# Per-head bookkeeping of the pipelined attention block: query/key tile, score-maximum tile and far-bias tile looked up by head

A Trainium2 kernel in Tile, reviewed for correctness before it was run.

## The reference

~~~python
import numpy as np
import jax
import jax.numpy as jnp
def _softmax(x, axis=-1):
    return jax.nn.softmax(x, axis=axis)
def _gelu(x):
    return jax.nn.gelu(x, approximate=True)
def _silu(x):
    return jax.nn.silu(x)
def _sigmoid(x):
    return jax.nn.sigmoid(x)
def _layernorm(x, axis=-1, eps=1e-05):
    m = jnp.mean(x, axis=axis, keepdims=True)
    v = jnp.var(x, axis=axis, keepdims=True)
    return (x - m) / jnp.sqrt(v + eps)
def _scatter_add(tgt, idx, src, axis=0):
    return tgt.at[idx].add(src)
def _segment_sum(src, seg, n):
    return jax.ops.segment_sum(src, seg, n)
kernel_name = 'mk_macaron_d1_jaxref_r4_93890f'
def setup_inputs(seed: int=0):
    np.random.seed(seed)
    _w = jnp.asarray
    def _L0_attn_setup():
        import math
        import jax, jax.numpy as jnp
        import numpy as np
        D_HIDDEN = 256
        NB_HEADS = 16
        NUM_BUCKETS = 32
        MAX_DISTANCE = 128
        B, L = (2, 256)
        def _relative_position_bucket(relative_position, num_buckets=NUM_BUCKETS, max_distance=MAX_DISTANCE):
            n = -relative_position
            num_buckets = num_buckets // 2
            ret = (n < 0).astype(jnp.int32) * num_buckets
            n = jnp.abs(n)
            max_exact = num_buckets // 2
            is_small = n < max_exact
            val_if_large = max_exact + (jnp.log(jnp.maximum(n, 1).astype(jnp.float32) / max_exact) / math.log(max_distance / max_exact) * (num_buckets - max_exact)).astype(jnp.int32)
            val_if_large = jnp.minimum(val_if_large, num_buckets - 1)
            return ret + jnp.where(is_small, n, val_if_large)
        def layer_normalize(p):
            mean = jnp.mean(p, axis=-1, keepdims=True)
            st_dev = jnp.sqrt(jnp.mean((p - mean) ** 2, axis=-1, keepdims=True))
            return (p - mean) / st_dev
        def _encoder_block(x, Wq, bq, Wk, bk, Wv, bv, Wo, bo, rel_bias, W1, b1, W2, b2):
            d_batch, q_len, d = x.shape
            d_head = d // NB_HEADS
            q = x @ Wq.T + bq
            k = x @ Wk.T + bk
            v = x @ Wv.T + bv
            qm = q.reshape(d_batch * NB_HEADS, q_len, d_head)
            km = k.reshape(d_batch * NB_HEADS, q_len, d_head)
            vm = v.reshape(d_batch * NB_HEADS, q_len, d_head)
            att = jnp.einsum('nqd,nkd->nqk', qm, km)
            att = jax.nn.softmax(att, axis=-1)
            rel_pos = jnp.arange(q_len)[:, None] - jnp.arange(q_len)[None, :]
            buckets = _relative_position_bucket(rel_pos)
            single = rel_bias[buckets]
            batch_pos = jnp.transpose(jnp.tile(single, (1, 1, d_batch)), (2, 0, 1))
            att_out = jnp.einsum('nqk,nkd->nqd', att + batch_pos, vm)
            att_out = att_out.reshape(d_batch, q_len, d) @ Wo.T + bo
            att_block = layer_normalize(att_out + x)
            ff = (att_block @ W1.T + b1) @ W2.T + b2
            return layer_normalize(ff + att_block)
        key = jax.random.key(seed)
        ks = jax.random.split(key, 16)
        s = 1.0 / math.sqrt(D_HIDDEN)
        return {'x': jax.random.normal(ks[0], (B, L, D_HIDDEN), jnp.float32), 'Wq': jax.random.normal(ks[1], (D_HIDDEN, D_HIDDEN), jnp.float32) * s, 'bq': jax.random.normal(ks[2], (D_HIDDEN,), jnp.float32) * s, 'Wk': jax.random.normal(ks[3], (D_HIDDEN, D_HIDDEN), jnp.float32) * s, 'bk': jax.random.normal(ks[4], (D_HIDDEN,), jnp.float32) * s, 'Wv': jax.random.normal(ks[5], (D_HIDDEN, D_HIDDEN), jnp.float32) * s, 'bv': jax.random.normal(ks[6], (D_HIDDEN,), jnp.float32) * s, 'Wo': jax.random.normal(ks[7], (D_HIDDEN, D_HIDDEN), jnp.float32) * s, 'bo': jax.random.normal(ks[8], (D_HIDDEN,), jnp.float32) * s, 'rel_bias': jax.random.normal(ks[9], (NUM_BUCKETS, NB_HEADS), jnp.float32) * 0.02, 'W1': jax.random.normal(ks[10], (D_HIDDEN, D_HIDDEN), jnp.float32) * s, 'b1': jax.random.normal(ks[11], (D_HIDDEN,), jnp.float32) * s, 'W2': jax.random.normal(ks[12], (D_HIDDEN, D_HIDDEN), jnp.float32) * s, 'b2': jax.random.normal(ks[13], (D_HIDDEN,), jnp.float32) * s}
    _L0_attn_in = _L0_attn_setup()
    def _L0_ffn_setup():
        import jax, jax.numpy as jnp
        import numpy as np
        LATENT = 256
        LEAF_W = 64
        DEPTH = 4
        N_LEAVES = 2 ** DEPTH
        N_NODES = 2 ** DEPTH - 1
        B, S = (4, 512)
        def _fff_params(key, prefix):
            ks = jax.random.split(key, 4)
            d, h, l, n = (LATENT, LEAF_W, N_LEAVES, N_NODES)
            s_in = 1.0 / np.sqrt(d).astype(np.float32)
            s_h = 1.0 / np.sqrt(h).astype(np.float32)
            return {f'{prefix}_node_w': jax.random.normal(ks[0], (n, d), jnp.float32) * s_in, f'{prefix}_node_b': jax.random.normal(ks[1], (n,), jnp.float32) * s_in, f'{prefix}_w1': jax.random.normal(ks[2], (l, d, h), jnp.float32) * s_in, f'{prefix}_b1': jnp.zeros((l, h), jnp.float32), f'{prefix}_w2': jax.random.normal(ks[3], (l, h, d), jnp.float32) * s_h, f'{prefix}_b2': jnp.zeros((l, d), jnp.float32)}
        def _fff(x, node_w, node_b, w1, b1, w2, b2):
            Bx, Sx, D = x.shape
            xf = x.reshape(-1, D)
            N = xf.shape[0]
            cur = jnp.zeros((N,), jnp.int32)
            for _ in range(DEPTH):
                pw = node_w[cur]
                score = jnp.einsum('nd,nd->n', xf, pw) + node_b[cur]
                cur = 2 * cur + 1 + (score >= 0).astype(jnp.int32)
            leaf = cur - N_NODES
            sel = jax.nn.one_hot(leaf, N_LEAVES, dtype=xf.dtype)
            hidden_all = jax.nn.relu(jnp.einsum('nd,ldh->lnh', xf, w1) + b1[:, None, :])
            hidden = hidden_all * sel.T[:, :, None]
            out = jnp.einsum('lnh,lho->no', hidden, w2) + sel @ b2
            return out.reshape(Bx, Sx, D)
        key = jax.random.key(seed)
        kx, kq, kk, kv = jax.random.split(key, 4)
        inp = {'x': jax.random.normal(kx, (B, S, LATENT), jnp.float32)}
        inp.update(_fff_params(kq, 'q'))
        inp.update(_fff_params(kk, 'k'))
        inp.update(_fff_params(kv, 'v'))
        return inp
    _L0_ffn_in = _L0_ffn_setup()
    _d = {'L0_attn_x': _L0_attn_in['x'], 'L0_attn_Wq': _L0_attn_in['Wq'], 'L0_attn_bq': _L0_attn_in['bq'], 'L0_attn_Wk': _L0_attn_in['Wk'], 'L0_attn_bk': _L0_attn_in['bk'], 'L0_attn_Wv': _L0_attn_in['Wv'], 'L0_attn_bv': _L0_attn_in['bv'], 'L0_attn_Wo': _L0_attn_in['Wo'], 'L0_attn_bo': _L0_attn_in['bo'], 'L0_attn_rel_bias': _L0_attn_in['rel_bias'], 'L0_attn_W1': _L0_attn_in['W1'], 'L0_attn_b1': _L0_attn_in['b1'], 'L0_attn_W2': _L0_attn_in['W2'], 'L0_attn_b2': _L0_attn_in['b2'], 'L0_ffn_q_node_w': _L0_ffn_in['q_node_w'], 'L0_ffn_q_node_b': _L0_ffn_in['q_node_b'], 'L0_ffn_q_w1': _L0_ffn_in['q_w1'], 'L0_ffn_q_b1': _L0_ffn_in['q_b1'], 'L0_ffn_q_w2': _L0_ffn_in['q_w2'], 'L0_ffn_q_b2': _L0_ffn_in['q_b2'], 'L0_ffn_k_node_w': _L0_ffn_in['k_node_w'], 'L0_ffn_k_node_b': _L0_ffn_in['k_node_b'], 'L0_ffn_k_w1': _L0_ffn_in['k_w1'], 'L0_ffn_k_b1': _L0_ffn_in['k_b1'], 'L0_ffn_k_w2': _L0_ffn_in['k_w2'], 'L0_ffn_k_b2': _L0_ffn_in['k_b2'], 'L0_ffn_v_node_w': _L0_ffn_in['v_node_w'], 'L0_ffn_v_node_b': _L0_ffn_in['v_node_b'], 'L0_ffn_v_w1': _L0_ffn_in['v_w1'], 'L0_ffn_v_b1': _L0_ffn_in['v_b1'], 'L0_ffn_v_w2': _L0_ffn_in['v_w2'], 'L0_ffn_v_b2': _L0_ffn_in['v_b2']}
    _x0 = _d['L0_attn_x']
    _d['L0_attn_x'] = jax.random.normal(jax.random.fold_in(jax.random.key(seed), 1), (2, 2048, 256), dtype=_x0.dtype)
    del _x0
    return _d
def reference(L0_attn_x, L0_attn_Wq, L0_attn_bq, L0_attn_Wk, L0_attn_bk, L0_attn_Wv, L0_attn_bv, L0_attn_Wo, L0_attn_bo, L0_attn_rel_bias, L0_attn_W1, L0_attn_b1, L0_attn_W2, L0_attn_b2, L0_ffn_q_node_w, L0_ffn_q_node_b, L0_ffn_q_w1, L0_ffn_q_b1, L0_ffn_q_w2, L0_ffn_q_b2, L0_ffn_k_node_w, L0_ffn_k_node_b, L0_ffn_k_w1, L0_ffn_k_b1, L0_ffn_k_w2, L0_ffn_k_b2, L0_ffn_v_node_w, L0_ffn_v_node_b, L0_ffn_v_w1, L0_ffn_v_b1, L0_ffn_v_w2, L0_ffn_v_b2):
    def _L0_attn_ref(x, Wq, bq, Wk, bk, Wv, bv, Wo, bo, rel_bias, W1, b1, W2, b2):
        import math
        import jax, jax.numpy as jnp
        import numpy as np
        D_HIDDEN = 256
        NB_HEADS = 16
        NUM_BUCKETS = 32
        MAX_DISTANCE = 128
        B, L = (2, 256)
        def _relative_position_bucket(relative_position, num_buckets=NUM_BUCKETS, max_distance=MAX_DISTANCE):
            n = -relative_position
            num_buckets = num_buckets // 2
            ret = (n < 0).astype(jnp.int32) * num_buckets
            n = jnp.abs(n)
            max_exact = num_buckets // 2
            is_small = n < max_exact
            val_if_large = max_exact + (jnp.log(jnp.maximum(n, 1).astype(jnp.float32) / max_exact) / math.log(max_distance / max_exact) * (num_buckets - max_exact)).astype(jnp.int32)
            val_if_large = jnp.minimum(val_if_large, num_buckets - 1)
            return ret + jnp.where(is_small, n, val_if_large)
        def layer_normalize(p):
            mean = jnp.mean(p, axis=-1, keepdims=True)
            st_dev = jnp.sqrt(jnp.mean((p - mean) ** 2, axis=-1, keepdims=True))
            return (p - mean) / st_dev
        def _encoder_block(x, Wq, bq, Wk, bk, Wv, bv, Wo, bo, rel_bias, W1, b1, W2, b2):
            d_batch, q_len, d = x.shape
            d_head = d // NB_HEADS
            q = x @ Wq.T + bq
            k = x @ Wk.T + bk
            v = x @ Wv.T + bv
            qm = q.reshape(d_batch * NB_HEADS, q_len, d_head)
            km = k.reshape(d_batch * NB_HEADS, q_len, d_head)
            vm = v.reshape(d_batch * NB_HEADS, q_len, d_head)
            att = jnp.einsum('nqd,nkd->nqk', qm, km)
            att = jax.nn.softmax(att, axis=-1)
            rel_pos = jnp.arange(q_len)[:, None] - jnp.arange(q_len)[None, :]
            buckets = _relative_position_bucket(rel_pos)
            single = rel_bias[buckets]
            batch_pos = jnp.transpose(jnp.tile(single, (1, 1, d_batch)), (2, 0, 1))
            att_out = jnp.einsum('nqk,nkd->nqd', att + batch_pos, vm)
            att_out = att_out.reshape(d_batch, q_len, d) @ Wo.T + bo
            att_block = layer_normalize(att_out + x)
            ff = (att_block @ W1.T + b1) @ W2.T + b2
            return layer_normalize(ff + att_block)
        return _encoder_block(x, Wq, bq, Wk, bk, Wv, bv, Wo, bo, rel_bias, W1, b1, W2, b2)
    def _L0_ffn_ref(x, q_node_w, q_node_b, q_w1, q_b1, q_w2, q_b2, k_node_w, k_node_b, k_w1, k_b1, k_w2, k_b2, v_node_w, v_node_b, v_w1, v_b1, v_w2, v_b2):
        import jax, jax.numpy as jnp
        import numpy as np
        LATENT = 256
        LEAF_W = 64
        DEPTH = 4
        N_LEAVES = 2 ** DEPTH
        N_NODES = 2 ** DEPTH - 1
        B, S = (4, 512)
        def _fff_params(key, prefix):
            ks = jax.random.split(key, 4)
            d, h, l, n = (LATENT, LEAF_W, N_LEAVES, N_NODES)
            s_in = 1.0 / np.sqrt(d).astype(np.float32)
            s_h = 1.0 / np.sqrt(h).astype(np.float32)
            return {f'{prefix}_node_w': jax.random.normal(ks[0], (n, d), jnp.float32) * s_in, f'{prefix}_node_b': jax.random.normal(ks[1], (n,), jnp.float32) * s_in, f'{prefix}_w1': jax.random.normal(ks[2], (l, d, h), jnp.float32) * s_in, f'{prefix}_b1': jnp.zeros((l, h), jnp.float32), f'{prefix}_w2': jax.random.normal(ks[3], (l, h, d), jnp.float32) * s_h, f'{prefix}_b2': jnp.zeros((l, d), jnp.float32)}
        def _fff(x, node_w, node_b, w1, b1, w2, b2):
            Bx, Sx, D = x.shape
            xf = x.reshape(-1, D)
            N = xf.shape[0]
            cur = jnp.zeros((N,), jnp.int32)
            for _ in range(DEPTH):
                pw = node_w[cur]
                score = jnp.einsum('nd,nd->n', xf, pw) + node_b[cur]
                cur = 2 * cur + 1 + (score >= 0).astype(jnp.int32)
            leaf = cur - N_NODES
            sel = jax.nn.one_hot(leaf, N_LEAVES, dtype=xf.dtype)
            hidden_all = jax.nn.relu(jnp.einsum('nd,ldh->lnh', xf, w1) + b1[:, None, :])
            hidden = hidden_all * sel.T[:, :, None]
            out = jnp.einsum('lnh,lho->no', hidden, w2) + sel @ b2
            return out.reshape(Bx, Sx, D)
        q = _fff(x, q_node_w, q_node_b, q_w1, q_b1, q_w2, q_b2)
        k = _fff(x, k_node_w, k_node_b, k_w1, k_b1, k_w2, k_b2)
        v = _fff(x, v_node_w, v_node_b, v_w1, v_b1, v_w2, v_b2)
        scale = 1.0 / np.sqrt(LATENT).astype(np.float32)
        attn = jax.nn.softmax(jnp.einsum('bqd,bkd->bqk', q, k) * scale, axis=-1)
        return jnp.einsum('bqk,bkd->bqd', attn, v)
    x = L0_attn_x
    x = x + 0.5 * _L0_ffn_ref(_layernorm(x, axis=-1), L0_ffn_q_node_w, L0_ffn_q_node_b, L0_ffn_q_w1, L0_ffn_q_b1, L0_ffn_q_w2, L0_ffn_q_b2, L0_ffn_k_node_w, L0_ffn_k_node_b, L0_ffn_k_w1, L0_ffn_k_b1, L0_ffn_k_w2, L0_ffn_k_b2, L0_ffn_v_node_w, L0_ffn_v_node_b, L0_ffn_v_w1, L0_ffn_v_b1, L0_ffn_v_w2, L0_ffn_v_b2)
    x = x + _L0_attn_ref(_layernorm(x, axis=-1), L0_attn_Wq, L0_attn_bq, L0_attn_Wk, L0_attn_bk, L0_attn_Wv, L0_attn_bv, L0_attn_Wo, L0_attn_bo, L0_attn_rel_bias, L0_attn_W1, L0_attn_b1, L0_attn_W2, L0_attn_b2)
    x = x + 0.5 * _L0_ffn_ref(_layernorm(x, axis=-1), L0_ffn_q_node_w, L0_ffn_q_node_b, L0_ffn_q_w1, L0_ffn_q_b1, L0_ffn_q_w2, L0_ffn_q_b2, L0_ffn_k_node_w, L0_ffn_k_node_b, L0_ffn_k_w1, L0_ffn_k_b1, L0_ffn_k_w2, L0_ffn_k_b2, L0_ffn_v_node_w, L0_ffn_v_node_b, L0_ffn_v_w1, L0_ffn_v_b1, L0_ffn_v_w2, L0_ffn_v_b2)
    return x
_drawn_inputs = setup_inputs
def setup_inputs(seed=0):
    import zlib
    import numpy as np
    out = dict(_drawn_inputs(seed))
    spreads = {'L0_ffn_q_b1': (0.0, 0.8),
     'L0_ffn_q_b2': (0.0, 0.8),
     'L0_ffn_k_b1': (0.0, 0.8),
     'L0_ffn_k_b2': (0.0, 0.8),
     'L0_ffn_v_b1': (0.0, 0.439),
     'L0_ffn_v_b2': (0.0, 0.294)}
    factors = {'L0_ffn_q_node_w': 8.0,
     'L0_ffn_q_node_b': 8.0,
     'L0_ffn_q_w1': 8.0,
     'L0_ffn_q_w2': 8.0,
     'L0_ffn_k_node_w': 8.0,
     'L0_ffn_k_node_b': 8.0,
     'L0_ffn_k_w1': 8.0,
     'L0_ffn_k_w2': 8.0,
     'L0_ffn_v_node_b': 3.33}
    for name, (base, spread) in spreads.items():
        noise = np.random.default_rng([zlib.crc32(name.encode()), seed]).standard_normal(out[name].shape)
        drawn = base * np.exp(spread * noise) if base else spread * noise
        out[name] = jnp.asarray(drawn.astype(out[name].dtype))
    for name, factor in factors.items():
        out[name] = (out[name] * factor).astype(out[name].dtype)
    return out
~~~

## The kernel before

This version read memory that it had not written, or went out of bounds:

~~~text
RuntimeError: Attempt to read data for sbuf tensor mx_8871 (id: 1315) accessed memory that's partially uninitialized
~~~

~~~python
from contextlib import ExitStack
import numpy as np
import concourse.bass as bass
from concourse import mybir
F32 = mybir.dt.float32
F32R = mybir.dt.float32r
BF = mybir.dt.bfloat16
U32 = mybir.dt.uint32
AF = mybir.ActivationFunctionType
ALU = mybir.AluOpType
AX = mybir.AxisListType
DRAM = bass.MemoryType.DRAM
PSUM = bass.MemoryType.PSUM
P = 128
S = 2048
D = 256
NB = 16
NF = 3
NL = 16
NN = 15
NT = 31
NOV = NT - NL
SL = NT * P
WC = 388
VA = 17
FK, FV, FQ = 0, 1, 2
class Net:
    def __init__(self, tc, ctx, I, out):
        self.tc, self.nc, self.I, self.out = tc, tc.nc, I, out
        pool = lambda n, b, **k: ctx.enter_context(tc.tile_pool(name=n, bufs=b, **k))
        self.const = pool("const", 1)
        self.sb = pool("sb", 2)
        self.ps = pool("ps", 2, space=PSUM)
        self.dr = pool("dr", 1, space=DRAM)
        self.setup()
    def at(self, t):
        self.tc.cur_priority = int(t)
    def big(self, name):
        return self.sb.tile([P, 4368], F32, name=name, tag="big", bufs=4)
    def psT(self, name="psT", tag="T"):
        return self.ps.tile([P, 512], F32, name=name, tag=tag, bufs={"T": 2, "acc": 1, "bg": 1}[tag])
    def setup(self):
        nc, I, c = self.nc, self.I, self.const
        def load(name, shape, src, eng=None):
            t = c.tile(shape, F32, name=name)
            (eng or nc.sync).dma_start(t, src)
            return t
        self.ident = load("ident", [P, P], I["ident"])
        self.nwT = load("nwT", [P, 2, NF * NN], I["node_wT"].rearrange("(c p) n -> p c n", p=P))
        nb = load("nb", [P, NF * NN], I["node_b"].broadcast_to((P, NF * NN)))
        self.nnb = c.tile([P, NF * NN], F32, name="nnb")
        nc.vector.tensor_scalar(self.nnb, nb, -1.0, None, ALU.mult)
        self.iot = load("iot", [P, 64], I["iot"])
        tri32 = load("tri32", [P, P], I["tri"])
        self.tri = c.tile([P, P], BF, name="trib")
        nc.vector.tensor_copy(self.tri, tri32)
        self.onesb = c.tile([P, P], BF, name="onesb")
        nc.vector.memset(self.onesb, 1.0)
        self.mhalf = c.tile([P, 16], F32, name="mhalf")
        nc.vector.memset(self.mhalf, -0.5)
        self.hid = []
        for k in range(4):
            h = c.tile([P, P], F32, name=f"hid{k}")
            nc.vector.memset(h[64:65, :], 1.0)
            self.hid.append(h)
        self.hidn = 0
        zero = self.sb.tile([P, D], F32, name="zero", tag="row", bufs=12)
        nc.vector.memset(zero, 0.0)
        self.XS, self.YS = [], [[], []]
        for f in range(NF):
            x = self.dr.tile([SL, D], F32, name=f"xs{f}")
            nc.scalar.dma_start(
                x.rearrange("(a p) d -> p a d", p=P), zero[:, None, :].broadcast_to((P, NT, D))
            )
            self.XS.append(x)
            for b in range(2):
                self.YS[b].append(self.dr.tile([SL, D], F32, name=f"ys{b}{f}"))
        self.st = [dict() for _ in range(2)]
    def late_setup(self):
        nc, I, c = self.nc, self.I, self.const
        def load(name, shape, src):
            t = c.tile(shape, F32, name=name)
            nc.sync.dma_start(t, src)
            return t
        ch = "(c p) n -> p c n"
        self.WqT = load("WqT", [P, 2, D], I["WqT"].rearrange(ch, p=P))
        self.WkT = load("WkT", [P, 2, D], I["WkT"].rearrange(ch, p=P))
        self.WvT = load("WvT", [P, 2, D], I["WvT"].rearrange(ch, p=P))
        self.WoT = load("WoT", [P, 2, D], I["WoT"].rearrange(ch, p=P))
        self.bqk = load("bqk", [P, 2, 2], I["bqk"].rearrange("w (c p) -> p w c", p=P))
        self.bv = load("bv", [P, D], I["bv"].broadcast_to((P, D)))
        self.bo = load("bo", [P, D], I["bo"].broadcast_to((P, D)))
        self.b12 = load("b2", [P, D], I["b2"].broadcast_to((P, D)))
        self.rb = load("rb", [P, 2, 16], I["rb2"].broadcast_to((P, 2, 16)))
        self.far = load("far", [P, 2, P], I["farm"])
        ones = c.tile([P, 16], F32, name="ones")
        nc.vector.memset(ones, 1.0)
        self.one = self.dr.tile([1, S], F32, name="oned")
        nc.sync.dma_start(self.one.rearrange("o (p a) -> (o p) a", p=P), ones)
        w1 = self.sb.tile([P, 2, D], F32, name="w1", tag="xs", bufs=3)
        w2 = self.sb.tile([P, 2, D], F32, name="w2", tag="xs", bufs=3)
        b1 = self.sb.tile([P, 2], F32, name="b1", tag="b1", bufs=1)
        nc.sync.dma_start(w1, I["W1"].rearrange(ch, p=P))
        nc.sync.dma_start(w2, I["W2T"].rearrange(ch, p=P))
        nc.sync.dma_start(b1, I["b1"].rearrange("o (c p) -> p (o c)", p=P))
        self.W12 = c.tile([P, 2, D], F32, name="W12")
        for m in range(2):
            ps = self.psT("psw", "bg")
            for k in range(2):
                nc.tensor.matmul(ps[:, :D], w1[:, k, m * P : (m + 1) * P], w2[:, k, :], start=k == 0, stop=k == 1)
            nc.vector.tensor_copy(self.W12[:, m, :], ps[:, :D])
        ps = self.psT("psw", "bg")
        for k in range(2):
            nc.tensor.matmul(ps[:, :D], b1[:, k : k + 1].broadcast_to((P, P)), w2[:, k, :], start=k == 0, stop=k == 1)
        nc.vector.tensor_tensor(self.b12, ps[:, :D], self.b12, ALU.add)
        dd = lambda n, s, dt=F32: self.dr.tile(s, dt, name=n)
        self.X1 = [dd(f"x1{b}", [S, D]) for b in range(2)]
        self.X2 = [dd(f"x2{b}", [S, D]) for b in range(2)]
        self.H = [dd(f"hh{b}", [S, D]) for b in range(2)]
        self.QD = [dd(f"qd{b}", [2, D, S]) for b in range(2)]
        self.KD = [dd(f"kd{b}", [2, D, S]) for b in range(2)]
        self.VD = [dd(f"vd{b}", [S, NB * VA]) for b in range(2)]
        self.NBD = [dd(f"nbd{b}", [S, D]) for b in range(2)]
    def stats(self, x, mv):
        st = self.sb.tile([P, 6], F32, name="bnst", tag="bnst", bufs=3)
        self.nc.vector.bn_stats(st, x)
        self.nc.vector.bn_aggr(mv, st)
    def rstd(self, mv, n, eps):
        r = self.sb.tile([P, n], F32, name="rstd", tag=f"rstd{n}", bufs=3)
        v = self.sb.tile([P, n], F32, name="veps", tag=f"veps{n}", bufs=3)
        self.nc.vector.tensor_scalar(v, mv, eps, None, ALU.add)
        self.nc.gpsimd.tensor_tensor(r, v, self.mhalf[:, :n], ALU.pow)
        return r
    def route_group(self, b, g, src):
        nc = self.nc
        st = self.st[b]
        if g == 0:
            st["xn"] = [None] * 4
            st["bits"] = self.sb.tile([P, NB, NF * NN], BF, name="bits", tag="bits", bufs=1)
        xt = self.sb.tile([P, 4, D], F32, name="xn", tag="xn", bufs=4)
        st["xn"][g] = xt
        nc.sync.dma_start(xt, src[g * 512 : (g + 1) * 512].rearrange("(i p) d -> p i d", p=P))
        mv = self.sb.tile([P, 4, 2], F32, name="mv", tag="mv4", bufs=2)
        for i in range(4):
            self.stats(xt[:, i], mv[:, i])
        r = self.rstd(mv[:, :, 1], 4, 1e-5)
        sc = self.psT("psc", "bg")
        for i in range(4):
            nc.vector.tensor_scalar(xt[:, i], xt[:, i], mv[:, i, 0:1], r[:, i : i + 1], ALU.subtract, ALU.mult)
        xT = self.sb.tile([P, 2, 512], F32, name="xT", tag="xT4", bufs=1)
        for c in range(2):
            pt = self.psT("ptr", "T")
            for i in range(4):
                nc.tensor.transpose(pt[:, i * P : (i + 1) * P], xt[:, i, c * P : (c + 1) * P], self.ident)
            nc.scalar.copy(xT[:, c, :], pt)
        for i in range(4):
            for c in range(2):
                nc.tensor.matmul(
                    sc[:, i * 64 : i * 64 + NF * NN], xT[:, c, i * P : (i + 1) * P], self.nwT[:, c, :],
                    start=c == 0, stop=c == 1,
                )
        nc.vector.tensor_tensor(
            st["bits"][:, 4 * g : 4 * g + 4, :],
            sc[:, :256].rearrange("p (i n) -> p i n", i=4)[:, :, : NF * NN],
            self.nnb[:, None, :].broadcast_to((P, 4, NF * NN)),
            ALU.is_ge,
        )
    def route_sort(self, b):
        nc, v = self.nc, self.nc.vector
        st = self.st[b]
        G = NB * NF
        bits = st["bits"].rearrange("p i (f n) -> p (i f) n", f=NF)
        T = lambda n, s, dt=F32, bufs=1: self.sb.tile(s, dt, name=n, tag=n, bufs=bufs)
        R = lambda n, s: self.sb.tile(s, F32, name=n, tag="rt", bufs=2)
        cur = None
        for lev in range(4):
            w = 1 << lev
            nx = T(f"oh{lev}", [P, G, 2 * w], BF)
            n4 = nx.rearrange("p g (w t) -> p g w t", t=2)
            bl = bits[:, :, w - 1 : 2 * w - 1]
            if lev == 0:
                v.tensor_copy(n4[:, :, :, 1], bl)
                v.tensor_scalar(n4[:, :, :, 0], bl, -1.0, 1.0, ALU.mult, ALU.add)
            else:
                v.tensor_tensor(n4[:, :, :, 1], cur, bl, ALU.mult)
                v.tensor_tensor(n4[:, :, :, 0], cur, n4[:, :, :, 1], ALU.subtract)
            cur = nx
        oh = cur.rearrange("p g l -> p (g l)")
        W = NF * NL
        ex = T("ex0", [P, NB * W], BF)
        v.memset(ex[:, :W], 0.0)
        v.tensor_copy(ex[:, W:], oh[:, : (NB - 1) * W])
        for k in range(4):
            s = W << k
            e2 = T(f"ex{(k + 1) % 2}", [P, NB * W], BF) if k != 0 else T("ex1", [P, NB * W], BF)
            v.tensor_copy(e2[:, :s], ex[:, :s])
            v.tensor_tensor(e2[:, s:], ex[:, s:], ex[:, : NB * W - s], ALU.add)
            ex = e2
        psr = self.ps.tile([P, 1024], F32, name="psr", tag="S", bufs=2)
        for lo, hi in ((0, 512), (512, NB * W)):
            nc.tensor.matmul(psr[:, lo:hi], self.tri, oh[:, lo:hi], start=True, stop=False)
            nc.tensor.matmul(psr[:, lo:hi], self.onesb, ex[:, lo:hi], start=False, stop=True)
        psn = self.psT("psn", "bg")
        nc.tensor.matmul(psn[:, :W], self.onesb, ex[:, (NB - 1) * W :], start=True, stop=False)
        nc.tensor.matmul(psn[:, :W], self.onesb, oh[:, (NB - 1) * W :], start=False, stop=True)
        cnt = T("cnt", [P, W])
        v.tensor_copy(cnt, psn[:, :W])
        i128 = self.iot[:, 0:15]
        il = self.iot[:, 16:32]
        gt = R("gt", [P, W, 15])
        v.tensor_tensor(
            gt, cnt.unsqueeze(2).broadcast_to((P, W, 15)), i128[:, None, :].broadcast_to((P, W, 15)), ALU.is_gt
        )
        oc = T("oc", [P, NF, NL])
        v.tensor_reduce(oc.rearrange("p f l -> p (f l)"), gt, AX.X, ALU.add)
        inc = T("inc0", [P, NF, NL])
        v.tensor_copy(inc, oc)
        for k in range(4):
            s = 1 << k
            i2 = T(f"inc{(k + 1) % 2}", [P, NF, NL])
            v.tensor_copy(i2[:, :, :s], inc[:, :, :s])
            v.tensor_tensor(i2[:, :, s:], inc[:, :, s:], inc[:, :, : NL - s], ALU.add)
            inc = i2
        le = R("le", [P, NF * NOV, NL])
        incx = R("incx", [P, NF, NOV, NL])
        v.tensor_copy(incx, inc.unsqueeze(2).broadcast_to((P, NF, NOV, NL)))
        v.tensor_tensor(
            le.rearrange("p (f t) l -> p f (t l)", f=NF),
            incx.rearrange("p f t l -> p f (t l)"),
            self.iovf[:, None, :].broadcast_to((P, NF, NOV * NL)), ALU.is_le,
        )
        lf = T("lf", [P, NF * NOV])
        v.tensor_reduce(lf, le, AX.X, ALU.add)
        v.tensor_scalar(lf, lf, 15.0, 128.0, ALU.min, ALU.mult)
        wix = T("wix", [P, NF * NOV], U32, 2)
        v.tensor_tensor(wix, lf, self.wbase, ALU.add)
        st["wix"] = wix
        gl = T("gl", [P, NF, NL])
        v.tensor_tensor(gl, inc, oc, ALU.subtract)
        v.tensor_tensor(gl, gl, il[:, None, :].broadcast_to((P, NF, NL)), ALU.subtract)
        v.tensor_scalar(gl, gl, 15.0, 128.0, ALU.add, ALU.mult)
        glx = gl.rearrange("p f l -> p (f l)")[:, None, :].broadcast_to((P, NB, W))
        r3 = psr[:, : NB * W].rearrange("p (i w) -> p i w", i=NB)
        t1 = R("t1", [P, NB, W])
        t2 = R("t2", [P, NB, W])
        v.scalar_tensor_tensor(t1, r3, 128.0, glx, ALU.is_ge, ALU.mult)
        v.tensor_tensor(t2, r3, self.il128[:, None, :].broadcast_to((P, NB, W)), ALU.add)
        v.tensor_tensor(t1, t1, t2, ALU.add)
        v.tensor_tensor(t1.rearrange("p i w -> p (i w)"), t1.rearrange("p i w -> p (i w)"), oh, ALU.mult)
        sl = T("sl", [P, G])
        v.tensor_reduce(sl, t1.rearrange("p i (f l) -> p (i f) l", f=NF), AX.X, ALU.add)
        pos = T("pos", [P, NB, NF], U32, 2)
        v.tensor_copy(pos.rearrange("p i f -> p (i f)"), sl)
        st["pos"] = pos
    def scatter(self, b, f, i):
        tc, st = self.tc, self.st[b]
        m = self.nc.gpsimd.indirect_dma_start(
            out=self.XS[f], out_offset=bass.IndirectOffsetOnAxis(ap=st["pos"][:, i, f : f + 1], axis=0),
            in_=st["xn"][i // 4][:, i % 4], in_offset=None,
        )
        key = f"xs{f}_{b}_{st['ph']}"
        tc.declare_no_dep(m.ins, group=key, reason="the rows are distinct slots")
        tc.add_to_no_dep_group(key, m.ins)
    def mlp(self, b, f, u, tags=("bg",)):
        nc, st = self.nc, self.st[b]
        ts = [t for t in (2 * u, 2 * u + 1) if t < NT]
        n = len(ts)
        tg = lambda k: tags[k % len(tags)]
        xs = self.sb.tile([P, 2, D], F32, name="xs", tag="xs", bufs=3)
        nc.sync.dma_start(
            xs[:, :n], self.XS[f][2 * u * P : (2 * u + n) * P].rearrange("(t p) d -> p t d", p=P)
        )
        w = self.sb.tile([P, 2, WC], F32, name="w", tag="w", bufs=3)
        if 2 * u < NL:
            nc.sync.dma_start(
                w, self.I["wt"][f * NL * P + 2 * u * P : f * NL * P + (2 * u + 2) * P].rearrange("(t p) d -> p t d", p=P)
            )
        else:
            for k, t in enumerate(ts):
                ix = st["wix"][:, f * NOV + t - NL : f * NOV + t - NL + 1]
                nc.gpsimd.indirect_dma_start(
                    out=w[:, k], out_offset=None, in_=self.I["wt"],
                    in_offset=bass.IndirectOffsetOnAxis(ap=ix, axis=0),
                )
        pt = self.psT("pxt", tg(3 * u))
        for k in range(n):
            for c in range(2):
                nc.tensor.transpose(pt[:, (2 * k + c) * P : (2 * k + c + 1) * P], xs[:, k, c * P : (c + 1) * P], self.ident)
        xT = self.sb.tile([P, 512], F32, name="mxT", tag="mxT", bufs=2)
        nc.scalar.copy(xT[:, : n * 256], pt[:, : n * 256])
        p1 = self.psT("p1", tg(3 * u + 1))
        for c in range(2):
            for k in range(n):
                nc.tensor.matmul(
                    p1[64 * k : 64 * k + 64, :P], w[:, k, c * 64 : c * 64 + 64], xT[:, (2 * k + c) * P : (2 * k + c + 1) * P],
                    start=c == 0, stop=c == 1,
                )
        hs = []
        for k in range(n):
            h = self.hid[self.hidn % 4]
            self.hidn += 1
            q = slice(64 * k, 64 * k + 64)
            nc.scalar.activation(h[0:64, :], p1[q, :P], AF.Relu, bias=w[q, k, 384:385])
            hs.append(h)
        p2 = self.psT("p2", tg(3 * u + 2))
        for k in range(n):
            nc.tensor.matmul(p2[:, k * D : (k + 1) * D], hs[k][0:65, :], w[0:65, k, P : P + D], start=True, stop=True)
        y = self.sb.tile([P, 2, D], F32, name="y", tag="ys", bufs=2)
        nc.vector.tensor_copy(y[:, :n].rearrange("p t d -> p (t d)"), p2[:, : n * D])
        nc.sync.dma_start(
            self.YS[b][f][2 * u * P : (2 * u + n) * P].rearrange("(t p) d -> p t d", p=P), y[:, :n]
        )
    def ungather(self, b, f, i, name):
        t = self.sb.tile([P, D], F32, name=name, tag="row", bufs=12)
        self.nc.gpsimd.indirect_dma_start(
            out=t, out_offset=None, in_=self.YS[b][f],
            in_offset=bass.IndirectOffsetOnAxis(ap=self.st[b]["pos"][:, i, f : f + 1], axis=0),
        )
        return t
    def ffn_kv(self, b, i0):
        nc, st = self.nc, self.st[b]
        if i0 == 0:
            for n in ("kh", "kl", "vh", "vl"):
                t = self.big(n)[:, :4096].bitcast(F32R)
                st[n] = t.rearrange("p (c k) -> p c k", c=2) if n[0] == "k" else t.rearrange("p (i d) -> p i d", i=NB)
        pt = self.psT("pkt", "T")
        p4 = pt.rearrange("p (c i t) -> p c i t", c=2, i=2)
        for k in range(2):
            kr = self.ungather(b, FK, i0 + k, "kr")
            for c in range(2):
                nc.tensor.transpose(p4[:, c, k], kr[:, c * P : (c + 1) * P], self.ident)
        ks = slice(i0 * P, (i0 + 2) * P)
        p3 = pt.rearrange("p (c k) -> p c k", c=2)
        nc.scalar.copy(st["kh"][:, :, ks], p3)
        nc.vector.tensor_tensor(st["kl"][:, :, ks], p3, st["kh"][:, :, ks].bitcast(F32), ALU.subtract)
        for k in range(2):
            i = i0 + k
            vr = self.ungather(b, FV, i, "vr")
            nc.scalar.copy(st["vh"][:, i], vr)
            nc.vector.tensor_tensor(st["vl"][:, i], vr, st["vh"][:, i].bitcast(F32), ALU.subtract)
    def ffn_q(self, b, i, src, dst):
        nc, st = self.nc, self.st[b]
        qr = self.ungather(b, FQ, i, "qr")
        pt = self.psT("pqt", "T")
        for c in range(2):
            nc.tensor.transpose(pt[:, c * P : (c + 1) * P], qr[:, c * P : (c + 1) * P], self.ident)
        qh = self.sb.tile([P, 2, P], F32R, name="qh", tag="qh", bufs=2)
        ql = self.sb.tile([P, 2, P], F32R, name="ql", tag="ql", bufs=2)
        p3 = pt[:, :256].rearrange("p (c k) -> p c k", c=2)
        nc.scalar.copy(qh, p3)
        nc.vector.tensor_tensor(ql, p3, qh.bitcast(F32), ALU.subtract)
        sh = [self.ps.tile([P, 1024], F32, name="s", tag="S", bufs=2) for _ in range(2)]
        terms = [(qh, c, r) for c in range(2) for r in ("kh", "kl")] + [(ql, c, "kh") for c in range(2)]
        m2 = self.sb.tile([P, 2], F32, name="m2", tag="m2", bufs=2)
        for h in range(2):
            for n, (q, c, r) in enumerate(terms):
                for k in range(2):
                    nc.tensor.matmul(
                        sh[h][:, k * 512 : k * 512 + 512], q[:, c, :], st[r][:, c, h * 1024 + k * 512 : h * 1024 + k * 512 + 512],
                        start=n == 0, stop=n == len(terms) - 1,
                    )
            nc.vector.tensor_reduce(m2[:, h : h + 1], sh[h], AX.X, ALU.max)
        nm = self.sb.tile([P, 1], F32, name="nm", tag="nm", bufs=2)
        nc.vector.tensor_scalar(nm, m2[:, 0:1], m2[:, 1:2], -1.0 / 16, ALU.max, ALU.mult)
        pr = [self.sb.tile([P, 1024], F32, name="pr", tag="P", bufs=6) for _ in range(2)]
        z2 = self.sb.tile([P, 2], F32, name="z2", tag="z2", bufs=2)
        for h in range(2):
            nc.scalar.activation(
                pr[h], sh[h], AF.Exp, bias=nm, scale=1.0 / 16, accum_out=z2[:, h : h + 1]
            )
        acc = self.psT("oacc", "acc")
        xr = self.sb.tile([P, D], F32, name="xr", tag="row", bufs=12)
        nc.sync.dma_start(xr, src[i * P : (i + 1) * P])
        for g in range(4):
            tp = self.psT("ppt", "T")
            for k in range(4):
                kb = 4 * g + k
                nc.tensor.transpose(tp[:, k * P : (k + 1) * P], pr[kb // 8][:, kb % 8 * P : (kb % 8 + 1) * P], self.ident)
            ph = self.sb.tile([P, 512], F32R, name="ph", tag="ph", bufs=2)
            pl = self.sb.tile([P, 512], F32R, name="pl", tag="pl", bufs=2)
            nc.scalar.copy(ph, tp)
            nc.vector.tensor_tensor(pl, tp, ph.bitcast(F32), ALU.subtract)
            for k in range(4):
                kb = 4 * g + k
                for n, (p, r) in enumerate(((ph, "vh"), (ph, "vl"), (pl, "vh"))):
                    nc.tensor.matmul(
                        acc[:, :D], p[:, k * P : (k + 1) * P], st[r][:, kb, :],
                        start=kb == 0 and n == 0, stop=kb == 15 and n == 2,
                    )
        z = self.sb.tile([P, 1], F32, name="z", tag="z", bufs=2)
        nc.vector.tensor_scalar(z, z2[:, 0:1], z2[:, 1:2], 2.0, ALU.add, ALU.mult)
        nc.vector.reciprocal(z, z)
        o = self.sb.tile([P, D], F32, name="o", tag="row", bufs=12)
        nc.vector.scalar_tensor_tensor(o, acc[:, :D], z, xr, ALU.mult, ALU.add)
        nc.sync.dma_start(dst[i * P : (i + 1) * P], o)
    def mid_prep(self, b, g):
        nc = self.nc
        h = self.sb.tile([P, 4, D], F32, name="h", tag="h4", bufs=1)
        nc.sync.dma_start(h, self.X1[b][g * 512 : (g + 1) * 512].rearrange("(i p) d -> p i d", p=P))
        mv = self.sb.tile([P, 4, 2], F32, name="mv", tag="mv4", bufs=2)
        for i in range(4):
            self.stats(h[:, i], mv[:, i])
        r = self.rstd(mv[:, :, 1], 4, 1e-5)
        for i in range(4):
            nc.vector.tensor_scalar(h[:, i], h[:, i], mv[:, i, 0:1], r[:, i : i + 1], ALU.subtract, ALU.mult)
        hT = self.sb.tile([P, 2, 512], F32, name="hT", tag="xT4", bufs=1)
        for c in range(2):
            pt = self.psT("pht", "bg")
            for i in range(4):
                nc.tensor.transpose(pt[:, i * P : (i + 1) * P], h[:, i, c * P : (c + 1) * P], self.ident)
            nc.scalar.copy(hT[:, c, :], pt)
        for i in range(4):
            nc.gpsimd.tensor_tensor(h[:, i], h[:, i], self.bo, ALU.add)
        nc.sync.dma_start(self.H[b][g * 512 : (g + 1) * 512].rearrange("(i p) d -> p i d", p=P), h)
        for w, (wt, dst) in enumerate(((self.WqT, self.QD), (self.WkT, self.KD))):
            for m in range(2):
                ps = self.psT("pqk", "bg")
                for c in range(2):
                    nc.tensor.matmul(ps, wt[:, c, m * P : (m + 1) * P], hT[:, c, :], start=c == 0, stop=c == 1)
                hi = self.sb.tile([P, 512], F32R, name="qhi", tag="ph", bufs=2)
                lo = self.sb.tile([P, 512], F32R, name="qlo", tag="pl", bufs=2)
                bias = self.bqk[:, w, m : m + 1]
                nc.scalar.activation(hi, ps, AF.Identity, bias=bias)
                nc.vector.scalar_tensor_tensor(lo, ps, bias, hi.bitcast(F32), ALU.add, ALU.subtract)
                rows = slice(m * P, (m + 1) * P)
                nc.sync.dma_start(dst[b][0, rows, g * 512 : (g + 1) * 512], hi.bitcast(F32))
                nc.sync.dma_start(dst[b][1, rows, g * 512 : (g + 1) * 512], lo.bitcast(F32))
        for i in range(4):
            ps = self.psT("pv", "bg")
            for c in range(2):
                nc.tensor.matmul(ps[:, :D], hT[:, c, i * P : (i + 1) * P], self.WvT[:, c, :], start=c == 0, stop=c == 1)
            va = self.sb.tile([P, NB, VA], F32, name="va", tag="va", bufs=2)
            nc.gpsimd.memset(va[:, :, 16:17], 1.0)
            nc.vector.tensor_tensor(
                va[:, :, 0:16], ps[:, :D].rearrange("p (c d) -> p c d", d=16),
                self.bv.rearrange("p (c d) -> p c d", d=16), ALU.add,
            )
            t = (4 * g + i) * P
            nc.sync.dma_start(self.VD[b][t : t + P], va.rearrange("p c e -> p (c e)"))
    def head_load(self, b, h):
        nc, st = self.nc, self.st[b]
        if h == 0:
            v = self.big("vv")
            nc.vector.memset(v[:, NB * NB * VA :], 0.0)
            for k in range(4):
                w = NB * VA * 4
                nc.sync.dma_start(
                    v[:, k * w : (k + 1) * w].rearrange("p (h e) -> p h e", h=4),
                    self.VD[b][k * 512 : (k + 1) * 512].rearrange("(h p) e -> p h e", p=P),
                )
            st["vv"] = v
        if h % 2 == 0:
            st["qka"] = self.big("qka")[:, :4096].bitcast(F32R).rearrange("p (w k) -> p w k", w=2)
        o = 64 * (h % 2)
        qka = st["qka"]
        tok = slice(h * P, (h + 1) * P)
        for w, src in ((0, self.QD[b]), (1, self.KD[b])):
            d3 = lambda r: qka[r : r + 16, w, :].bitcast(F32).rearrange("d (c t) -> d c t", c=NB)
            for r, hl in ((0, 0), (16, 1 if w == 0 else 0), (32, 0 if w == 0 else 1)):
                nc.sync.dma_start(d3(o + r), src[hl, :, tok].rearrange("(c d) t -> d c t", d=16))
        nc.sync.dma_start(qka[o + 48 : o + 49, 1, :].bitcast(F32), self.one)
        st[f"q{h % 2}"] = (qka, o)
        st["mx"] = self.sb.tile([P, NB, 4], F32, name="mx", tag="mx", bufs=2)
    def head_max(self, b, h, qb):
        nc, st = self.nc, self.st[b]
        qka, o = st[f"q{h % 2}"]
        mx = st["mx"]
        for k in range(4):
            ps = self.psT("pmx", "T")
            nc.tensor.matmul(
                ps, qka[o : o + 48, 0, qb * P : (qb + 1) * P], qka[o : o + 48, 1, k * 512 : (k + 1) * 512], start=True, stop=True
            )
            nc.vector.tensor_reduce(mx[:, qb, k : k + 1], ps, AX.X, ALU.max)
    def head_shift(self, b, h):
        nc, st = self.nc, self.st[b]
        qka, o = st[f"q{h % 2}"]
        m = self.sb.tile([P, NB], F32, name="m16", tag="m16", bufs=2)
        nc.vector.tensor_reduce(m, st["mx"], AX.X, ALU.max)
        pm = self.psT("pm", "bg")
        nc.tensor.transpose(pm[:NB, :P], m, self.ident)
        mr = self.sb.tile([NB, P], F32R, name="mr", tag="mr", bufs=2)
        nc.scalar.activation(mr, pm[:NB, :P], AF.Copy, scale=-1.0)
        nc.sync.dma_start(qka[o + 48 : o + 49, 0, :].bitcast(F32).rearrange("o (c t) -> o c t", c=NB), mr.bitcast(F32))
    def head_exp(self, b, h, kb):
        nc, st = self.nc, self.st[b]
        qka, o = st[f"q{h % 2}"]
        if kb == 0:
            st["pacc"] = self.psT("pacc", "acc")
        acc = st["pacc"]
        pt = [self.sb.tile([P, 1024], F32, name="pt", tag="P", bufs=6) for _ in range(2)]
        for k in range(2):
            ps = self.ps.tile([P, 1024], F32, name="pst", tag="S", bufs=2)
            for j in range(2):
                q0 = k * 1024 + j * 512
                nc.tensor.matmul(
                    ps[:, j * 512 : j * 512 + 512], qka[o : o + 49, 1, kb * P : (kb + 1) * P], qka[o : o + 49, 0, q0 : q0 + 512],
                    start=True, stop=True,
                )
            nc.scalar.activation(pt[k], ps, AF.Exp)
        v0 = (h * NB + kb) * VA
        for j in range(4):
            nc.tensor.matmul(
                acc[32 * j : 32 * j + 32, :], st["vv"][:, v0 : v0 + 32], pt[j // 2][:, j % 2 * 512 : j % 2 * 512 + 512],
                start=kb == 0, stop=kb == NB - 1, tile_position=(0, 32 * j),
            )
    def head_bias(self, b, h):
        nc, st = self.nc, self.st[b]
        tb = self.sb.tile([P, 3, P], F32, name="tb", tag="tb", bufs=2)
        nc.sync.dma_start(tb, self.I["toep"][h])
        vn = self.sb.tile([P, NB, 16], F32, name="vn", tag="row", bufs=12)
        nc.sync.dma_start(
            vn, self.VD[b].rearrange("t (c e) -> (t c) e", e=VA)[h * S : (h + 1) * S, 0:16].rearrange("(j p) d -> p j d", p=P)
        )
        vf = vn.rearrange("p j d -> p (j d)")
        ps = self.psT("pnb", "bg")
        nc.tensor.matmul(ps[:, :256], tb[:, 1], vf, start=True, stop=False)
        nc.tensor.matmul(ps[:, 16:256], tb[:, 0], vf[:, 0:240], start=False, stop=False)
        nc.tensor.matmul(ps[:, 0:240], tb[:, 2], vf[:, 16:256], start=False, stop=True)
        nb = self.sb.tile([P, NB, 16], F32, name="nbt", tag="row", bufs=12)
        nc.scalar.copy(nb.rearrange("p j d -> p (j d)"), ps[:, :256])
        nc.sync.dma_start(
            self.NBD[b].rearrange("t (c d) -> (t c) d", d=16)[h * S : (h + 1) * S].rearrange("(j p) d -> p j d", p=P), nb
        )
        sv = self.sb.tile([P, 2, 16], F32, name="sv", tag="sv", bufs=2)
        v3 = st["vv"][:, h * NB * VA : (h + 1) * NB * VA].rearrange("p (c e) -> p e c", e=VA)[:, 0:16, :]
        nc.vector.tensor_reduce(sv[:, 0], v3, AX.X, ALU.add)
        nc.vector.tensor_scalar(sv[:, 1], sv[:, 0], self.rb[:, 1, h : h + 1], None, ALU.mult)
        nc.vector.tensor_scalar(sv[:, 0], sv[:, 0], self.rb[:, 0, h : h + 1], None, ALU.mult)
        pf = self.psT("pf", "bg")
        for k in range(2):
            nc.tensor.matmul(pf[:, :16], self.far[:, k], sv[:, k], start=k == 0, stop=k == 1)
        fs = self.sb.tile([P, 16], F32, name="fs", tag="fs", bufs=2)
        nc.vector.tensor_copy(fs, pf[:, :16])
        st["fs"] = fs
    def head_out(self, b, h):
        nc, st, v = self.nc, self.st[b], self.nc.vector
        ac = self.sb.tile([P, 512], F32, name="ac", tag="mxT", bufs=2)
        nc.scalar.copy(ac, st["pacc"])
        pt = self.psT("pot", "bg")
        for m in range(4):
            nc.tensor.transpose(pt[:, m * P : (m + 1) * P], ac[:, m * P : (m + 1) * P], self.ident)
        t4 = pt.rearrange("p (m j e) -> p j m e", m=4, j=4)
        rz = self.sb.tile([P, 4, 4, 1], F32, name="rz", tag="rz", bufs=2)
        v.reciprocal(rz, t4[:, :, :, 16:17])
        row = lambda n: self.sb.tile([P, D], F32, name=n, tag="row", bufs=12)
        a = row("a")
        v.tensor_tensor(
            a.rearrange("p (j m d) -> p j m d", j=4, m=4), t4[:, :, :, 0:16], rz.broadcast_to((P, 4, 4, 16)), ALU.mult
        )
        tok = slice(h * P, (h + 1) * P)
        nb = row("nb")
        nc.sync.dma_start(nb, self.NBD[b][tok])
        hb = row("hb")
        nc.sync.dma_start(hb, self.H[b][tok])
        x1 = row("x1")
        nc.sync.dma_start(x1, self.X1[b][tok])
        nc.gpsimd.tensor_tensor(
            nb.rearrange("p (c d) -> p c d", d=16), nb.rearrange("p (c d) -> p c d", d=16),
            st["fs"][:, None, :].broadcast_to((P, 16, 16)), ALU.add,
        )
        v.tensor_tensor(a, a, nb, ALU.add)
        def mm(x, wt, nm):
            tp = self.psT("pat", "bg")
            for c in range(2):
                nc.tensor.transpose(tp[:, c * P : (c + 1) * P], x[:, c * P : (c + 1) * P], self.ident)
            xT = self.sb.tile([P, D], F32, name="aT", tag="row", bufs=12)
            nc.scalar.copy(xT, tp[:, :D])
            ps = self.psT(nm, "bg")
            for c in range(2):
                nc.tensor.matmul(ps[:, :D], xT[:, c * P : (c + 1) * P], wt[:, c, :], start=c == 0, stop=c == 1)
            return ps
        def norm(p, out):
            mv = self.sb.tile([P, 2], F32, name="mv1", tag="mv1", bufs=2)
            self.stats(p, mv)
            r = self.sb.tile([P, 1], F32, name="r1", tag="r1", bufs=2)
            nc.gpsimd.tensor_tensor(r, mv[:, 1:2], self.mhalf[:, :1], ALU.pow)
            v.tensor_scalar(out, p, mv[:, 0:1], r, ALU.subtract, ALU.mult)
        ps = mm(a, self.WoT, "pwo")
        v.tensor_tensor(a, ps[:, :D], hb, ALU.add)
        norm(a, hb)
        ps = mm(hb, self.W12, "pw12")
        nc.gpsimd.tensor_tensor(nb, hb, self.b12, ALU.add)
        v.tensor_tensor(a, ps[:, :D], nb, ALU.add)
        norm(a, nb)
        nc.gpsimd.tensor_tensor(x1, x1, nb, ALU.add)
        nc.sync.dma_start(self.X2[b][tok], x1)
def build(tc, I, out):
    with ExitStack() as ctx:
        n = Net(tc, ctx, I, out)
        n.iovf = n.const.tile([P, NOV * NL], F32, name="iovf")
        n.nc.sync.dma_start(n.iovf, I["iovf"])
        n.wbase = n.const.tile([P, NF * NOV], F32, name="wbase")
        n.nc.sync.dma_start(n.wbase, I["wbase"])
        n.il128 = n.const.tile([P, NF * NL], F32, name="il128")
        n.nc.sync.dma_start(n.il128, I["il128"])
        xin = [I["x"][b * S : (b + 1) * S] for b in range(2)]
        xout = [out[b * S : (b + 1) * S] for b in range(2)]
        order = (FK, FV, FQ)
        def spread(units, t0, t1):
            dt = (t1 - t0) / max(1, len(units))
            for k, u in enumerate(units):
                n.at(t0 + k * dt)
                u()
        def route_units(b, src, ph):
            def start():
                n.st[b]["ph"] = ph
            us = [start]
            us += [lambda g=g: n.route_group(b, g, src) for g in range(4)]
            return us
        def sort_units(b, tags):
            us = [lambda: n.route_sort(b)]
            for f in order:
                us += [lambda f=f, i=i: n.scatter(b, f, i) for i in range(NB)]
            for f in order:
                us += [lambda f=f, u=u: n.mlp(b, f, u, tags) for u in range(16)]
            return us
        def att_units(b, src, dst):
            us = [lambda i=i: n.ffn_kv(b, i) for i in range(0, NB, 2)]
            us += [lambda i=i: n.ffn_q(b, i, src, dst) for i in range(NB)]
            return us
        def heads(t0, b, nxt):
            pass
        t = 0
        spread(route_units(0, xin[0], 0), t, t + 20e3)
        spread(sort_units(0, ("bg", "T", "acc", "T")), t + 20e3, t + 180e3)
        spread([n.late_setup], t + 30e3, t + 31e3)
        t = 180e3
        A = 330e3
        spread(att_units(0, xin[0], n.X1[0]), t, t + A)
        spread(route_units(1, xin[1], 0), t - 20e3, t)
        spread(sort_units(1, ("bg",)), t, t + A - 30e3)
        t += A
        A = 230e3
        spread(att_units(1, xin[1], n.X1[1]), t, t + A)
        spread([lambda g=g: n.mid_prep(0, g) for g in range(4)], t - 30e3, t + A - 60e3)
        t += A
        hd = 44e3
        seq = [(b, h) for b in range(2) for h in range(NB)]
        n.at(t - 20e3)
        n.head_load(*seq[0])
        for s in range(len(seq) + 1):
            for kb in range(NB):
                n.at(t + s * hd + kb * hd / NB)
                if s > 0:
                    n.head_exp(*seq[s - 1], kb)
                if s < len(seq):
                    n.head_max(*seq[s], kb)
                if kb == 2 and s + 1 < len(seq):
                    n.at(t + s * hd + 6e3)
                    n.head_load(*seq[s + 1])
                if kb == 4 and s < len(seq):
                    n.head_bias(*seq[s])
                if s == 1 and kb == 8:
                    for g in range(4):
                        n.at(t + (1 + g) * hd)
                        n.mid_prep(1, g)
            if s > 0:
                n.at(t + s * hd + hd)
                n.head_out(*seq[s - 1])
            if s < len(seq):
                n.at(t + s * hd + hd - 2e3)
                n.head_shift(*seq[s])
            if s == NB:
                spread(route_units(0, n.X2[0], 1), t + (NB + 2) * hd, t + (NB + 3) * hd)
                spread(sort_units(0, ("bg",)), t + (NB + 3) * hd, t + (NB + 13) * hd)
        t += 33 * hd
        A = 330e3
        spread(att_units(0, n.X2[0], xout[0]), t, t + A)
        spread(route_units(1, n.X2[1], 1), t, t + 20e3)
        spread(sort_units(1, ("bg",)), t + 20e3, t + A)
        t += A
        spread(att_units(1, n.X2[1], xout[1]), t, t + 230e3)
_BT = (8, 12, 16, 23, 32, 46, 64, 91)
def _bucket(n):
    m = abs(n)
    r = m if m < 8 else 7 + sum(m >= t for t in _BT)
    return min(r, 15) + (16 if n < 0 else 0)
def host(inputs):
    a = {k: np.ascontiguousarray(v) for k, v in inputs.items()}
    A = lambda n: a["L0_attn_" + n]
    Fn = lambda p, n: a[f"L0_ffn_{p}_{n}"]
    f32 = np.float32
    order = ("k", "v", "q")
    I = {}
    I["x"] = A("x").reshape(2 * S, D)
    I["node_wT"] = np.concatenate([Fn(p, "node_w") for p in order], 0).T
    I["node_b"] = np.concatenate([Fn(p, "node_b") for p in order], 0)[None]
    wt = []
    for p in order:
        w1, b1, w2, b2 = (Fn(p, n) for n in ("w1", "b1", "w2", "b2"))
        t = np.zeros((NL, P, WC), f32)
        t[:, :, 0:64] = w1[:, :P]
        t[:, :, 64:128] = w1[:, P:]
        t[:, :64, 128:384] = w2
        t[:, 64, 128:384] = b2
        t[:, :64, 384] = b1
        t[:, 64:, 384] = b1
        wt.append(t.reshape(NL * P, WC))
    I["wt"] = np.concatenate(wt, 0)
    for n in ("Wq", "Wk", "Wv", "Wo"):
        I[n + "T"] = A(n).T
    I["W1"] = A("W1")
    I["W2T"] = A("W2").T
    I["bqk"] = np.stack([A("bq"), A("bk")])
    for n in ("bv", "bo", "b1", "b2"):
        I[n] = A(n)[None]
    rb = A("rel_bias")
    I["rb2"] = np.stack([rb[31], rb[15]])[None]
    kp, dl, qp = np.meshgrid(np.arange(P), np.arange(-1, 2), np.arange(P), indexing="ij")
    bk = np.vectorize(_bucket)(kp + 128 * dl - qp)
    I["toep"] = np.moveaxis(rb[bk], -1, 0)
    tt = np.arange(P) // 8
    dt = tt[None, :] - tt[:, None]
    I["farm"] = np.stack([dt >= 2, dt <= -2], 1).astype(f32)
    I["ident"] = np.eye(P, dtype=f32)
    I["tri"] = np.triu(np.ones((P, P), f32), 1)
    io = np.zeros((P, 64), f32)
    io[:, 0:15] = 128.0 * np.arange(1, 16)
    io[:, 16:32] = np.arange(16)
    io[:, 32] = np.arange(P)
    I["iot"] = io
    I["iovf"] = np.tile(np.repeat(np.arange(NOV), NL).astype(f32), (P, 1))
    I["wbase"] = (np.arange(P)[:, None] + NL * P * np.repeat(np.arange(NF), NOV)[None]).astype(f32)
    I["il128"] = np.tile(128.0 * np.arange(NL), (P, NF)).astype(f32)
    return {k: np.ascontiguousarray(v) for k, v in I.items()}
def kernel(**inputs):
    import concourse.bacc as _bacc
    import concourse.tile as _tile
    from concourse.bass_utils import run_bass_kernel_spmd as _run
    nc = _bacc.Bacc("TRN2", target_bir_lowering=False, num_devices=1)
    arrays = host(inputs)
    I = {n: nc.dram_tensor(n, v.shape, mybir.dt.from_np(v.dtype), kind="ExternalInput").ap() for n, v in arrays.items()}
    out = nc.dram_tensor("out", (2 * S, D), F32, kind="ExternalOutput").ap()
    with _tile.TileContext(nc) as tc:
        build(tc, I, out)
    r = _run(nc, [arrays], core_ids=[0])
    return np.asarray(r.results[0]["out"]).reshape(2, S, D)
~~~

## The change

The middle attention runs as a software pipeline. While the exponentials of one head run, the row maxima of the next are taken and the head after that is loaded. The change stores the query/key tile with its partition offset, the maxima tile `mx` and the far-bias row `fs` under the head number, so each stage finds the tile of its own head however far ahead the loader has run. Tile pools, tags, buffer counts and instruction order stay as they were.

~~~diff
--- before.py
+++ after.py
@@ -458,33 +458,33 @@
             d3 = lambda r: qka[r : r + 16, w, :].bitcast(F32).rearrange("d (c t) -> d c t", c=NB)
             for r, hl in ((0, 0), (16, 1 if w == 0 else 0), (32, 0 if w == 0 else 1)):
                 nc.sync.dma_start(d3(o + r), src[hl, :, tok].rearrange("(c d) t -> d c t", d=16))
         nc.sync.dma_start(qka[o + 48 : o + 49, 1, :].bitcast(F32), self.one)
-        st[f"q{h % 2}"] = (qka, o)
-        st["mx"] = self.sb.tile([P, NB, 4], F32, name="mx", tag="mx", bufs=2)
+        st["q", h] = (qka, o)
+        st["mx", h] = self.sb.tile([P, NB, 4], F32, name="mx", tag="mx", bufs=2)
     def head_max(self, b, h, qb):
         nc, st = self.nc, self.st[b]
-        qka, o = st[f"q{h % 2}"]
-        mx = st["mx"]
+        qka, o = st["q", h]
+        mx = st["mx", h]
         for k in range(4):
             ps = self.psT("pmx", "T")
             nc.tensor.matmul(
                 ps, qka[o : o + 48, 0, qb * P : (qb + 1) * P], qka[o : o + 48, 1, k * 512 : (k + 1) * 512], start=True, stop=True
             )
             nc.vector.tensor_reduce(mx[:, qb, k : k + 1], ps, AX.X, ALU.max)
     def head_shift(self, b, h):
         nc, st = self.nc, self.st[b]
-        qka, o = st[f"q{h % 2}"]
+        qka, o = st["q", h]
         m = self.sb.tile([P, NB], F32, name="m16", tag="m16", bufs=2)
-        nc.vector.tensor_reduce(m, st["mx"], AX.X, ALU.max)
+        nc.vector.tensor_reduce(m, st["mx", h], AX.X, ALU.max)
         pm = self.psT("pm", "bg")
         nc.tensor.transpose(pm[:NB, :P], m, self.ident)
         mr = self.sb.tile([NB, P], F32R, name="mr", tag="mr", bufs=2)
         nc.scalar.activation(mr, pm[:NB, :P], AF.Copy, scale=-1.0)
         nc.sync.dma_start(qka[o + 48 : o + 49, 0, :].bitcast(F32).rearrange("o (c t) -> o c t", c=NB), mr.bitcast(F32))
     def head_exp(self, b, h, kb):
         nc, st = self.nc, self.st[b]
-        qka, o = st[f"q{h % 2}"]
+        qka, o = st["q", h]
         if kb == 0:
             st["pacc"] = self.psT("pacc", "acc")
         acc = st["pacc"]
         pt = [self.sb.tile([P, 1024], F32, name="pt", tag="P", bufs=6) for _ in range(2)]
@@ -530,9 +530,9 @@
         for k in range(2):
             nc.tensor.matmul(pf[:, :16], self.far[:, k], sv[:, k], start=k == 0, stop=k == 1)
         fs = self.sb.tile([P, 16], F32, name="fs", tag="fs", bufs=2)
         nc.vector.tensor_copy(fs, pf[:, :16])
-        st["fs"] = fs
+        st["fs", h] = fs
     def head_out(self, b, h):
         nc, st, v = self.nc, self.st[b], self.nc.vector
         ac = self.sb.tile([P, 512], F32, name="ac", tag="mxT", bufs=2)
         nc.scalar.copy(ac, st["pacc"])
@@ -555,9 +555,9 @@
         x1 = row("x1")
         nc.sync.dma_start(x1, self.X1[b][tok])
         nc.gpsimd.tensor_tensor(
             nb.rearrange("p (c d) -> p c d", d=16), nb.rearrange("p (c d) -> p c d", d=16),
-            st["fs"][:, None, :].broadcast_to((P, 16, 16)), ALU.add,
+            st["fs", h][:, None, :].broadcast_to((P, 16, 16)), ALU.add,
         )
         v.tensor_tensor(a, a, nb, ALU.add)
         def mm(x, wt, nm):
             tp = self.psT("pat", "bg")
~~~

## The check

The check is the build for the chip, then a run in the instruction-level simulator with its race detector on. The run must end, and the outputs must be finite and agree with the reference within bounds. The ways it can end:

A. it passes
B. a data race: two accesses to the same memory (SBUF, PSUM or DRAM) that nothing orders, a PSUM bank conflict among them
C. a semaphore race: a wait that different increments can meet, or an increment or clear that is not ordered with a wait and can change what the wait sees
D. deadlock or hang: instructions wait on each other for ever, whether the build finds the cycle, the simulator stops, or the run times out
E. NaN or inf turns up in an output or on the way
F. wrong values: finite, but they differ from the reference by more than the check allows
G. a read of memory that was never written or still holds another tile's data, or an access out of bounds
H. the build refuses the kernel: no space, an operand or instruction that the hardware rules do not allow, or a check of the builder such as low-precision accumulation
I. the chip stops the program with an error

## The review, before the run

**What the old lookup did.** At `kb == 2` of stage s, `head_load(*seq[s + 1])` replaced `st["mx"]`. `head_max` of head s then wrote blocks 3..15 into the new tile, and `head_shift` read that tile with blocks 0..2 unwritten. This matches the reported error. Two sibling faults had the same cause. `st[f"q{h % 2}"]` of head s-1 was replaced by that of s+1, and `st["fs"]` of head s-1 by that of s.

**Keys now.** `self.st[b]` separates the batches and the key holds h, so nothing collides. Other shared entries:
- `pacc` is set at `kb == 0` of stage s and read by `head_out(s-1)` at the end of that stage.
- `vv` is set once per batch.
- `qka` is replaced only at even h, and the odd head uses it in its own `head_load`.

**Slots in program order.**
- `mx`, bufs=2: head s+1 first writes at stage s+1, after `head_shift(s)` was traced. Safe.
- `fs`, bufs=2: s-1 and s are both live at `head_out(s-1)`. s+1 is written after it. Exactly enough.
- `big`, bufs=4: `vv` plus at most two pair tiles. At stage 15 the live tiles are `vv` of batch 0, the pair 14/15, `vv` of batch 1 and its first pair. That is four, and pair 12/13 ended at stage 14.
- PSUM: T 2 + acc 1 + bg 1 + S 2×2 banks = 8. No routine needs two `bg` tiles live at once.
- `row`, bufs=12: `head_out` takes 6 and `head_bias` takes 2.
- `mxT` is shared by `mlp` and `ac`, and each use is short.

Phase-1 routing is traced after stage 16. Its `bg` tiles may delay later heads, but it needs only `X2[0]`, complete by then. No cycle.

**Uninitialised reads.**
- `head_max` reads 48 rows, filled by three 16-row loads for each of q and k.
- `head_exp` reads row 48 as well: ones on the key side, `mr` on the query side.
- For odd heads the rows are 64..112.
- `vv[:, v0 : v0 + 32]` reaches 4335 + 32 = 4367 of 4368, and the tail from 4352 is memset.
- `mx` now gets all 16×4 columns before the reduction.

**PSUM.** Four output slices of `acc` lie in four quadrants. The Trainium skill's PSUM page puts the clearing by a first matmul at bank × quadrant, so `start=kb == 0` in one slice does not disturb another. In `head_bias` the first matmul covers all 256 columns before the two shifted ones add. Where ScalarE and VectorE read one bank, as for `hi`/`lo`, the second needs the first's result.

**DRAM.** `NBD`, `H`, `X1`, `X2`, `QD`, `KD` and `VD` are pool tiles, so Tile orders their accesses. Scatter groups carry batch and phase. Later groups follow the pattern already run for batch 1 in phase 0.

**Layouts.** Keys and queries are ordered (c, t), and softmax does not care about key order. After the transpose, c = 4j + m matches `"p (m j e) -> p j m e"`. The bias uses true order t·16 + c: blocks of 128 are 8 tokens, matching `np.arange(P) // 8`. The buckets 31 and 15 and the thresholds agree with the reference. `W12`, `b12` and both normalisations agree too.

**Build.** The changed lookups give operands of the same shapes and partition offsets as before, and the previous version already got through the build.

**Numerics, the least trusted place.** The factor 8 on the q and k weights gives q and k of about 45 and logits with a spread near 2000, so the FFN attention is almost an argmax. The hi/lo float32r terms keep roughly fp32 accuracy, or a few 1e-3 in a logit. A near tie then moves x by about 4e-4. A routing sign or argmax flip in the second FFN is possible but should touch very few rows. In the middle attention, rounding the maximum in `mr` cancels between numerator and the ones column.

`head_exp`, `head_out` and the whole second FFN have never run past this point, so some risk remains there.

Chances: A 69%, B 4%, C 1%, D 5%, E 2%, F 12%, G 4%, H 2%, I 1%.

Forecast: A

## The result

The version passed the check.

## Why

The earlier error decides what the change had to repair. It names `mx_8871` as partially uninitialised. In stage 0, `head_max` of head 0 wrote blocks 0, 1 and 2 into its own tile. At `kb == 2`, `head_load` of head 1 then put a new tile into the single entry `st["mx"]`. Blocks 3 to 15 went into that new tile, and `head_shift` of head 0 reduced all 16 blocks of it, with 0 to 2 never written.

**`mx`.** With `st["mx", h]`, the writer `mx = st["mx", h]` and the reader `nc.vector.tensor_reduce(m, st["mx", h], AX.X, ALU.max)` name the same tile, and all 16 × 4 columns are written before the reduction. Two slots suffice: the tile of head s+2 is first written in stage s+2, after `head_shift` of head s in code order.

**Query/key tile.** Under the old key, within a batch, head s+1 replaced the entry of head s-1 at `kb == 2` of stage s, while `head_exp` of s-1 still had trips 3 to 15 to go. Had only `mx` been changed, those trips would have taken a tile whose query row `o + 48` was still unwritten, because `head_shift` of s+1 comes a stage later. That would be another refused read (not run). `qka, o = st["q", h]` removes it.

**`fs`.** `head_bias` of s runs at `kb == 4`, and `head_out` of s-1 follows the `kb` loop of that stage. Under one key, heads 0 to 14 of each batch would have added the next head's far bias: finite but wrong (not run). Two `fs` tiles are live at that point, which is exactly `bufs=2`.

**`big`.** In the head pipeline the peak is four: at stage 15, `vv` of batch 0, pair 14/15, `vv` of batch 1 and its first pair. The next pair is loaded at stage 17, when the first two are finished.

**Edge of `vv`.** The last slice ends at 4335 + 32 = 4367, inside the 4368 columns. `nc.vector.memset(v[:, NB * NB * VA :], 0.0)` covers 4352 onward. Without it, the last block of head 15 would read unwritten columns (not run).

**PSUM.** The PSUM tags fill exactly eight banks. The four slices `acc[32 * j : 32 * j + 32, :]` share a bank but lie in different quadrants. The Trainium skill's PSUM page says that a first matmul clears bits per bank × quadrant, so the four groups do not disturb each other.

**Second FFN.** At s = 16, `n.head_out(*seq[s - 1])` stands before `spread(route_units(0, n.X2[0], 1), ...)` in the code. All of `X2[0]` therefore has an earlier writer, and Tile orders the read after it.

**Numerics.** Row 48 gives every key of a query the same shift, so rounding of `mr` cancels between the numerator and the ones column.

The pass does not show how close the output came to the bound, whether any routing decision or near tie flipped, or how much slack the schedule had.

## On a chip

The Trainium skill's page "ScalarE: Activation LUTs" measures `Exp` off by up to 165 ULP for inputs in [1, 2), and nothing shown says whether the simulator reproduces this or the chip's float32r matmul rounding. The second FFN routes on the sign of a score and its attention logits are large, so small differences there could matter on a chip; no chip run is shown.

## The review in hindsight

The forecast was right. The deciding step was checking the replacement of every per-head entry, by `head_load(*seq[s + 1])` at `kb == 2` and by `head_bias(*seq[s])` at `kb == 4`, instead of only the entry in the error. That gave the `mx` fault and both siblings, and showed that all three were rekeyed. The slot counts for `big`, `fs` and `mx` then closed the obvious way for longer-lived tiles to fail.

One support was right but given without its reason. "Later groups follow the pattern already run for batch 1 in phase 0" assumes that the failed run had got through batch 1's scatters. Head 0 reads only batch 0's data, but its `vv` and `qka` take slots of tag `big`, and batch 1's `kh`, `kl`, `vh` and `vl`, traced earlier, hold all four until the last `ffn_q` of batch 1. That call gathers rows computed from batch 1's scatters, so a run that reached the reduction of `mx` had got through them. The group key `xs{f}_{b}_{st['ph']}`, which keeps batch and phase apart, is a second ground.

The numeric estimates (logit spread near 2000, x moved by about 4e-4) agree with the pass but are not confirmed by it.

## What to carry to other kernels

When a pipelined loop loads ahead, list every entry kept in shared state and write down the stage where each is set and the last stage where it is read. Any entry replaced before that last read needs a key that no other item takes until then, such as the item's number. Fix all such entries together: an uninitialised-read message names only the first one reached, and a sibling whose replacement is already written would give wrong numbers instead of an error. Then recount the slots of each tag over the corrected lifetimes, batch boundaries included.
